# A change to a kernel

A Trainium2 kernel in raw Bass. Each change is traced through the code before it is run; then its result is given, and at the end why.

## The inputs

From the reference program:

~~~python
kernel_name = 'mk_vit_tower_cls_d2_tok_img768_r4_31c7b2'
~~~

The reference program's inputs, by name, type and shape:

~~~text
x: float32 [32, 3, 128, 128]
cls_tok: float32 [1, 1, 192]
L0_tok_a1_n1g: float32 [147]
L0_tok_a1_n1b: float32 [147]
L0_tok_a1_kqvw: float32 [147, 192]
L0_tok_a1_kqvb: float32 [192]
L0_tok_a1_projw: float32 [64, 64]
L0_tok_a1_projb: float32 [64]
L0_tok_a1_n2g: float32 [64]
L0_tok_a1_n2b: float32 [64]
L0_tok_a1_w1: float32 [64, 64]
L0_tok_a1_b1: float32 [64]
L0_tok_a1_w2: float32 [64, 64]
L0_tok_a1_b2: float32 [64]
L0_tok_a1_w: float32 [32, 64]
L0_tok_a2_n1g: float32 [576]
L0_tok_a2_n1b: float32 [576]
L0_tok_a2_kqvw: float32 [576, 192]
L0_tok_a2_kqvb: float32 [192]
L0_tok_a2_projw: float32 [64, 64]
L0_tok_a2_projb: float32 [64]
L0_tok_a2_n2g: float32 [64]
L0_tok_a2_n2b: float32 [64]
L0_tok_a2_w1: float32 [64, 64]
L0_tok_a2_b1: float32 [64]
L0_tok_a2_w2: float32 [64, 64]
L0_tok_a2_b2: float32 [64]
L0_tok_a2_w: float32 [32, 64]
L0_tok_proj_w: float32 [576, 192]
L0_tok_proj_b: float32 [192]
L0_attn_QW_w: float32 [192, 192]
L0_attn_QW_b: float32 [192]
L0_attn_KW_w: float32 [192, 192]
L0_attn_KW_b: float32 [192]
L0_attn_VW_w: float32 [192, 192]
L0_attn_VW_b: float32 [192]
L0_attn_OW_w: float32 [192, 192]
L0_attn_OW_b: float32 [192]
L0_ffn_ln1_g: float32 [192]
L0_ffn_ln1_b: float32 [192]
L0_ffn_qkv_w: float32 [576, 192]
L0_ffn_proj_w: float32 [192, 192]
L0_ffn_proj_b: float32 [192]
L0_ffn_ln2_g: float32 [192]
L0_ffn_ln2_b: float32 [192]
L0_ffn_gate_w: float32 [8, 192]
L0_ffn_gate_b: float32 [8]
L0_ffn_w1: float32 [8, 768, 192]
L0_ffn_b1: float32 [8, 768]
L0_ffn_w2: float32 [8, 192, 768]
L0_ffn_b2: float32 [8, 192]
L1_attn_A_w1: float32 [192, 384]
L1_attn_A_b1: float32 [384]
L1_attn_A_w2: float32 [384, 16]
L1_attn_A_b2: float32 [16]
L1_attn_B_w1: float32 [192, 384]
L1_attn_B_b1: float32 [384]
L1_attn_B_w2: float32 [384, 16]
L1_attn_B_b2: float32 [16]
L1_attn_C_w1: float32 [192, 384]
L1_attn_C_b1: float32 [384]
L1_attn_C_w2: float32 [384, 16]
L1_attn_C_b2: float32 [16]
L1_attn_d_w1: float32 [192, 192]
L1_attn_d_b1: float32 [192]
L1_attn_d_w2: float32 [192, 192]
L1_attn_d_b2: float32 [192]
L1_attn_D_param: float32 [192]
L1_attn_log_dt: float32 [192]
L1_ffn_Wg: float32 [8, 192]
L1_ffn_bg: float32 [8]
L1_ffn_W1: float32 [8, 469, 192]
L1_ffn_W2: float32 [8, 469, 192]
L1_ffn_W3: float32 [8, 192, 469]
~~~

## The kernel

This version passes the check below. Parts that the changes do not touch are left out, as marked.

~~~python
from contextlib import ExitStack
import concourse.bass as bass
from concourse import mybir
from concourse.alu_op_type import AluOpType as ALU
ACT = mybir.ActivationFunctionType
F32 = mybir.dt.float32
I32, U32 = mybir.dt.int32, mybir.dt.uint32
AX_X = mybir.AxisListType.X
PARTS = 128
BANK = 512
IMAGES, CHANNELS, SIDE = 32, 3, 128
EMB, FEATS = 64, 32
EPS = 1e-5
def dram(ap, offset, dims):
    return bass.AP(ap.tensor, offset, [list(d) for d in dims])
def spread(ap, axis, n):
    shape = list(ap.shape)
    return ap.unsqueeze(axis).broadcast_to(shape[:axis] + [n] + shape[axis:])
def wait(eng, sem, n):
    if not isinstance(n, int) or n > 0:
        eng.wait_ge(sem, n)
class Stage:
    def __init__(self, nc, ctx, name):
        self.nc, self.ctx, self.name = nc, ctx, name
    def sbuf(self, name, shape, dtype=F32):
        return self.ctx.enter_context(self.nc.sbuf_tensor(f"{self.name}_{name}", shape, dtype))
    def psum(self):
        return self.ctx.enter_context(self.nc.psum_tensor(f"{self.name}_psum", [PARTS, 8 * BANK], F32))
    def sem(self, name):
        return self.nc.alloc_semaphore(name=f"{self.name}_{name}")
# ... lines 31 to 33 left out
    nc.gpsimd.affine_select(out=ident[:], in_=ident[:], compare_op=ALU.not_equal, fill=1.0, base=0,
                            pattern=[[-1, PARTS]], channel_multiplier=1).then_inc(done, 1)
# ... lines 36 to 64 left out
def performer(nc, name, src, dst, w, first, image=None):
# ... lines 66 to 75 left out
    COLS = 256
    with ExitStack() as ctx:
        st = Stage(nc, ctx, name)
        ps = st.psum()
        ident = st.sbuf("ident", [PARTS, PARTS])
# ... lines 81 to 86 left out
        b2 = st.sbuf("b2", [PARTS, EMB])
# ... lines 88 to 91 left out
        X = [st.sbuf(f"X{p}", [PARTS, 21, 35] if first else [PARTS, 4, dim]) for p in range(2)]
# ... lines 93 to 115 left out
        with ExitStack() as ctx2:
# ... lines 117 to 127 left out
            WB = s2.sbuf("WB", [PARTS, 2 * FEATS])
# ... lines 129 to 181 left out
            def _(act):
                if first:
                    pad.inside(act, s_sent)
                    pad.edges(act)
                    pad.arrived(act)
                act.wait_ge(s_ready, 1)
                for i in range(early):
                    load(act, i, i)
            @block.gpsimd
            def _(pool):
                make_identity(nc, pool, ident, s_id)
# ... lines 193 to 251 left out
        stats = st.sbuf("stats", [PARTS, tiles, 1 if first else 2, 6])
# ... lines 253 to 273 left out
        yT = st.sbuf("yT", [PARTS, tiles // 2, PARTS])
        G = st.sbuf("G", [PARTS, tiles // 2, PARTS])
        O = [st.sbuf(f"O{p}", [PARTS, tiles, EMB]) for p in range(2)]
        BDz = st.sbuf("BDz", [IMAGES, 33 * EMB])
        half = tiles // 2 * PARTS
# ... lines 279 to 295 left out
        def schedule(eng, body):
            for t in range(6):
                body(t, t % 2)
            with eng.Fori(6, steps, 2) as t:
                body(t, 0)
                body(t + 1, 1)
            for t in range(steps, steps + 4):
                body(t, t % 2)
        block = ctx.enter_context(nc.Block())
# ... lines 305 to 326 left out
            def body(t, p):
                if live(t) and not (isinstance(t, int) and t < early):
                    load(sp, t, p)
                if isinstance(t, int) and t == 1:
                    border()
                if live(t - 4):
                    store(t - 4, p)
# ... lines 334 to 368 left out
                        nc.gpsimd.tensor_tensor(out, tail, spread(spread(mv[:, :, 0], 2, 3), 3, 7), ALU.subtract).then_inc(s["tail"], 1)
                        pool.wait_ge(s["tail"], 2 * t + 1)
                        nc.gpsimd.tensor_tensor(hR[:, :, 0:rem], hR[:, :, 0:rem], spread(rstd[:], 2, rem), ALU.mult).then_inc(s["tail"], 1)
# ... lines 372 to 621 left out
DIM, SEQ, HALF = 192, 65, 96
TOKENS = IMAGES * SEQ
TILE, NTILE = 104, 20
def project(nc, src, dst, w, b, cls):
    steps, dim, taps = IMAGES // 2, 576, 9
    ktiles = [(128 * k, 128) for k in range(4)] + [(512, 65)]
    with ExitStack() as ctx:
        st = Stage(nc, ctx, "proj")
        ps = st.psum()
        ident = st.sbuf("ident", [PARTS, PARTS])
        W = st.sbuf("W", [PARTS, 5, DIM])
        DEPTH = 4
        X = [st.sbuf(f"X{p}", [PARTS, dim + 1]) for p in range(DEPTH)]
        XT = st.sbuf("XT", [PARTS, 5, PARTS])
        O = [st.sbuf(f"O{p}", [PARTS, DIM]) for p in range(2)]
        s_w, s_id, s_ones, s_cls = st.sem("w"), st.sem("id"), st.sem("ones"), st.sem("cls")
        s_in = [st.sem(f"in{p}") for p in range(DEPTH)]
        s_out = [st.sem(f"out{p}") for p in range(2)]
        s_t, s_ts, s_t5, s_mm, s_o = st.sem("t"), st.sem("ts"), st.sem("t5"), st.sem("mm"), st.sem("o")
        block = ctx.enter_context(nc.Block())
# ... lines 642 to 666 left out
        def _(pool):
            make_identity(nc, pool, ident, s_id)
            for x in X:
                last = nc.gpsimd.memset(x[:, dim:], 1.0)
            last.then_inc(s_ones, 1)
# ... lines 672 to 693 left out
        def _(act):
            for i in range(steps):
                act.wait_ge(s_t, 5 * i + 4)
                nc.scalar.copy(XT[:, 0:4, :].rearrange("p k c -> p (k c)"), ps[:, 0:BANK]).then_inc(s_ts, 1)
        @block.vector
        def _(dve):
            for i in range(steps):
                dve.wait_ge(s_t, 5 * i + 5)
                nc.vector.tensor_copy(XT[0:EMB + 1, 4, :], ps[0:EMB + 1, BANK:BANK + PARTS]).then_inc(s_t5, 1)
                dve.wait_ge(s_mm, i + 1)
                wait(dve, s_out[i % 2], 16 * (i // 2))
                nc.vector.tensor_copy(O[i % 2][:], ps[:, (2 + i % 2) * BANK:(2 + i % 2) * BANK + DIM]).then_inc(s_o, 1)
# ... lines 706 to 716 left out
HEADS = 12
def attention(nc, name, src, raw, rows, known, stats, w, second):
    HG = 6
    with ExitStack() as ctx:
        st = Stage(nc, ctx, name)
        xT = st.sbuf("xT", [HALF + 1, 2, TOKENS])
        ident = st.sbuf("ident", [PARTS, PARTS])
# ... lines 724 to 729 left out
        with ExitStack() as ctx2:
# ... lines 731 to 739 left out
            COLS, NCH, WB = 416, 5, 4
# ... lines 741 to 830 left out
            def _(dve):
                if second:
                    nc.vector.memset(bpad[:], 0.0).then_inc(s_c, 1)
                nc.vector.memset(oT[HALF:HALF + 1, :, :], 1.0)
                norm.normalise(dve)
                for n, (mat, g_, c) in enumerate(jobs):
                    dve.wait_ge(s_qk, n + 1)
                    nc.vector.tensor_copy((qT, kT)[mat][:, g_, COLS * c:COLS * c + COLS], ps[0:HALF, (WB + n % 4) * BANK:(WB + n % 4) * BANK + COLS]).then_inc(s_e, 1)
        with ExitStack() as ctx2:
# ... lines 840 to 847 left out
            S = s2.sbuf("S", [SEQ, 2, HG, SEQ])
            E = s2.sbuf("E", [SEQ, HEADS, SEQ])
# ... lines 850 to 862 left out
            def schedule(eng, body):
                for t in range(6):
                    body(t, t % 2)
                with eng.Fori(6, IMAGES - 1, 2) as t:
                    body(t, 0)
                    body(t + 1, 1)
                for t in range(IMAGES, IMAGES + 4):
                    body(t, t % 2)
# ... lines 871 to 903 left out
                        nc.vector.scalar_tensor_tensor(oT[0:HALF, :, columns(n)], bA[:, :, 0, :], own[:, 0:1], odd[:], ALU.mult, ALU.add).then_inc(s["sel"], 1)
# ... lines 905 to 912 left out
            def _(act):
                def body(t, p):
# ... lines 915 to 920 left out
                    if live(m):
                        act.wait_ge(s["sub"], m + 1)
                        wait(act, s["p"], m)
                        nc.scalar.activation(E[:].rearrange("p h k -> p (h k)"), S[:].rearrange("p g h k -> p (g h k)"), ACT.Exp,
                                             scale=0.25).then_inc(s["exp"], 1)
# ... lines 926 to 955 left out
        with ExitStack() as ctx2:
            s2 = Stage(nc, ctx2, name + "_last")
            ps = s2.psum()
            s_pr, s_res = s2.sem("pr"), s2.sem("res")
            block = ctx2.enter_context(nc.Block())
            @block.tensor
            def _(pe):
                for i in range(NTILE):
                    wait(pe, s_res, i - 7)
                    for kb in range(2):
                        last = nc.tensor.matmul(ps[0:TILE, (i % 8) * BANK:(i % 8) * BANK + DIM], oT[0:HALF + kb, kb, TILE * i:TILE * i + TILE],
                                                WT[0:HALF + kb, kb, 3, :], start=(kb == 0), stop=(kb == 1))
                    last.then_inc(s_pr, 1)
            @block.vector
            def _(dve):
                for i in range(NTILE):
                    dve.wait_ge(s_pr, i + 1)
                    nc.vector.tensor_tensor(rows[:, i, :], ps[0:TILE, (i % 8) * BANK:(i % 8) * BANK + DIM], rows[:, i, :], ALU.add).then_inc(s_res, 1)
                    if i >= 1:
                        dve.wait_ge(s_res, i)
# ... lines 976 to 982 stand in the diff
    PER = 4
    COPIES = 2 * (NTILE // PER)
    def __init__(self, nc, st, ps, src, rows, xT, ident, xn, affine=None, raw=None, known=None):
        self.nc, self.ps, self.src, self.rows, self.xT, self.ident, self.xn = nc, ps, src, rows, xT, ident, xn
        self.affine, self.raw, self.rounds = affine, raw, 2 if raw is not None else 1
        self.known = known
        self.stats = st.sbuf("norm_stats", [TILE, NTILE, 6]) if known is None or raw is not None else None
# ... lines 990 to 993 left out
        self.loaded, self.gains, self.ident_done, self.consts, self.stat, self.moment, self.root, self.normed, self.in_psum, self.turned = (
            st.sem("norm_" + n) for n in ("loaded", "gains", "ident", "consts", "stat", "moment", "root", "normed", "in_psum", "turned"))
    def load(self, sp):
        if self.src is not None:
            sp.dma_start(self.rows[:], dram(self.src, 0, [(DIM, TILE), (TILE * DIM, NTILE), (1, DIM)])).then_inc(self.loaded, 16)
        if self.affine:
            with self.nc.allow_non_contiguous_dma(reason="columns of the norm's gain and bias"):
                for n in range(2):
                    for kb in range(2):
                        sp.dma_start(self.gb[:, n, kb:kb + 1], dram(self.affine[n], HALF * kb, [(1, HALF), (1, 1)])).then_inc(self.gains, 16)
# ... lines 1004 to 1011 left out
    def normalise(self, dve):
        nc, rows, tmp = self.nc, self.rows, self.tmp
# ... lines 1014 to 1016 left out
        for r in range(self.rounds):
            frm = self.raw if r < self.rounds - 1 else rows
            if r == 0 and self.known is not None:
                stats = self.known
            else:
                stats = self.stats
# ... lines 1023 to 1028 left out
            to = self.xn if r == self.rounds - 1 else rows
            for i in range(NTILE):
                nc.vector.tensor_scalar(to[:, i, :], frm[:, i, :], tmp[:, 0, i:i + 1], self.rstd[:, i:i + 1], ALU.subtract, ALU.mult).then_inc(self.normed, 1)
    def turn(self, pe, then=None):
        for n in range(self.COPIES):
            g, kb = n // 2, n % 2
            wait(pe, self.turned, n - self.BANKS + 1)
# ... lines 1036 to 1040 left out
            last.then_inc(self.in_psum, 1)
# ... lines 1042 to 1045 left out
    def copy(self, act):
        if self.affine:
            act.wait_ge(self.gains, 64)
        for n in range(self.COPIES):
            g, kb = n // 2, n % 2
            act.wait_ge(self.in_psum, n + 1)
            out = self.xT[0:HALF, kb, self.PER * TILE * g:self.PER * TILE * (g + 1)]
            got = self.ps[0:HALF, (1 + n % self.BANKS) * BANK:(1 + n % self.BANKS) * BANK + self.PER * TILE]
            if self.affine:
# ... lines 1055 to 1098 stand in the diff
                    sp.dma_start(W1[0:HALF, :, c:c + wide], dram(w[m + "_w1"], 0, [(wide, HALF), (HALF * wide, 2), (1, wide)])).then_inc(s_w, 16)
# ... lines 1100 to 1146 stand in the diff
            def _(pe):
                pe.wait_ge(norm.ident_done, 2)
                norm.turn(pe)
# ... lines 1150 to 1166 stand in the diff
                    for ft in range(NL1):
                        c0, rows_ = l1(ft)
                        n = NL1 * g + ft
                        wait(pe, s_act, n - 3)
                        for kb in range(2):
                            k = HALF + kb
                            last = nc.tensor.matmul(ps[0:rows_, (n % 4) * BANK:(n % 4) * BANK + GROUP], W1[0:k, kb, c0:c0 + rows_],
                                                    xT[0:k, kb, GROUP * g:GROUP * g + GROUP], start=(kb == 0), stop=(kb == 1))
                        last.then_inc(s_l1, 1)
                    if g >= 1:
                        layer2(g - 1)
                layer2(groups - 1)
            @block.scalar
# ... lines 1180 to 1346 stand in the diff
    ntiles = (slots * TOKENS + PARTS - 1) // PARTS + EXPERTS - 1
    ntiles += ntiles % 2
    hidden = 469 if gated else 768
    fts = [(c, min(PARTS, hidden - c)) for c in range(0, hidden, PARTS)]
    nft = len(fts)
    wide = 2 * hidden if gated else hidden
    cut = hidden if gated else hidden // 2
    with ExitStack() as ctx:
        st = Stage(nc, ctx, name)
# ... lines 1356 to 1358 left out
        ident = st.sbuf("ident", [PARTS, PARTS])
        W1 = st.sbuf("W1", [HALF + 1, 2, EXPERTS, wide])
        W2 = st.sbuf("W2", [PARTS, nft, EXPERTS, DIM])
        B2 = None if gated else st.sbuf("B2", [PARTS, EXPERTS, DIM])
        with ExitStack() as ctx2:
            s2 = Stage(nc, ctx2, name + "_route")
            xT = s2.sbuf("xT", [HALF + 1, 2, TOKENS])
            xn = s2.sbuf("xn", [TILE, NTILE, DIM])
            ps = s2.psum()
            norm = NormedColumns(nc, s2, ps, None, rows, xT, ident, xn, None if gated else (w["lng"], w["lnb"]), known=known)
# ... lines 1369 to 1393 left out
            s_g, s_fill, s_zero, s_gt, s_gts, s_lg, s_cst, s_v, s_oh, s_rank, s_pos, s_exp, s_sc, s_up = (
# ... lines 1395 to 1399 left out
            s_b, s_t, s_e, s_gate = s2.sem("b"), s2.sem("t"), s2.sem("e"), s2.sem("gate")
# ... lines 1401 to 1425 left out
            def _(sp):
# ... lines 1427 to 1430 left out
                def body(e, p):
                    wait(sp, s_t, njobs * (e - 1))
                    sp.sem_inc(s_gate, 1)
                    for part in range(parts1):
                        frm = w["w1"][part]
# ... lines 1436 to 1451 left out
            def _(pool):
# ... lines 1453 to 1460 left out
                nc.gpsimd.affine_select(out=upper[:], in_=upper[:], compare_op=ALU.is_gt, fill=0.0, base=0,
                                        pattern=[[1, TILE]], channel_multiplier=-1).then_inc(s_up, 1)
# ... lines 1463 to 1594 left out
        with ExitStack() as ctx2:
# ... lines 1596 to 1612 left out
            def schedule(eng, body):
                for t in range(4):
                    body(t, t % 2)
                with eng.Fori(4, ntiles - 1, 2) as t:
                    body(t, 0)
                    body(t + 1, 1)
                body(ntiles, 0)
                body(ntiles + 1, 1)
# ... lines 1621 to 1630 left out
                def body(t, p):
                    if live(t):
                        wait(sp, s_xt, t - 1)
                        sp.sem_inc(s_gate, 1)
                        sp.dma_start(X[p][:], dram(xs, t * (PARTS * DIM), [(DIM, PARTS), (1, DIM)])).then_inc(s_in[p], 16)
                    if live(t - 2):
                        sp.wait_ge(s_y, t - 1)
                        sp.sem_inc(s_gate, 1)
                        sp.dma_start(dram(ys, (t - 2) * (PARTS * DIM), [(DIM, PARTS), (1, DIM)]), Y[p][:]).then_inc(s_out[p], 16)
# ... lines 1640 to 1701 left out
            def _(dve):
# ... lines 1703 to 1705 left out
                def body(t, p):
# ... lines 1707 to 1709 left out
                    if live(t):
                        dve.wait_ge(s_xt, t + 1)
                        wait(dve, s_l1, 2 * t)
                        for kb in range(2):
                            got = ps[0:HALF, PARTS * kb:PARTS * kb + PARTS]
# ... lines 1715 to 1743 left out
        with ExitStack() as ctx2:
# ... lines 1745 to 1751 left out
            def _(sp):
                if h_out is not None:
                    for q in range(5):
                        sp.wait_ge(s_v, slots * per * (q + 1))
                        sp.dma_start(dram(h_out, q * per * TILE * DIM, [(DIM, TILE), (TILE * DIM, per), (1, DIM)]), rows[:, per * q:per * q + per, :]).then_inc(s_out, 16)
                    sp.wait_ge(s_out, 80)
            @block.gpsimd
            def _(pool):
                for i in range(NTILE):
                    for k in range(slots):
                        nc.gpsimd.indirect_dma_start(out=Yg[k][:, i, :], out_offset=None, in_=dram(ys, 0, [(DIM, ntiles * PARTS), (1, DIM)]),
                                                     in_offset=bass.IndirectOffsetOnAxis(ap=pos[k][:, i:i + 1], axis=0)).then_inc(s_ga[k][i // per], 16)
            @block.vector
            def _(dve):
                if base is not None:
                    for i in range(NTILE):
                        nc.vector.tensor_tensor(rows[:, i, :], rows[:, i, :], base[:, i, :], ALU.add).then_inc(s_base, 1)
                    dve.wait_ge(s_base, NTILE)
                n = 0
                for q in range(5):
# ... lines 1772 to 1781 left out
                    if stats is not None:
                        dve.wait_ge(s_v, n)
                        for i in range(per * q, per * q + per):
                            nc.vector.bn_stats(stats[:, i, :], rows[:, i, :])
def tower(nc, a, out):
    def scratch(name, shape):
        return nc.dram_tensor(name, shape, F32, kind="Internal").ap()
    def under(prefix, names):
        return {n: a[prefix + n] for n in names}
    xpad = scratch("xpad", [IMAGES, CHANNELS, PAD_ROWS, PAD_COLS])
# ... lines 1792 to 1798 stand in the diff
    ssm_names = [m + s for m in "ABCd" for s in ("_w1", "_b1", "_w2", "_b2")] + ["D_param", "log_dt"]
    first = {"w": {c: (a["L0_attn_" + c.upper() + "W_w"], 0) for c in "qkvo"}, "b": {c: a["L0_attn_" + c.upper() + "W_b"] for c in "qkvo"}}
    second = {"w": {c: (a["L0_ffn_qkv_w"], DIM * i) for i, c in enumerate("qkv")}, "b": {"o": a["L0_ffn_proj_b"]},
              "lng": a["L0_ffn_ln1_g"], "lnb": a["L0_ffn_ln1_b"]}
    second["w"]["o"] = (a["L0_ffn_proj_w"], 0)
# ... lines 1804 to 1812 left out
    with nc.sbuf_tensor("stats_a", [TILE, NTILE, 6], F32) as stats_a, nc.sbuf_tensor("stats_b", [TILE, NTILE, 6], F32) as stats_b, \
            nc.sbuf_tensor("h_b", [TILE, NTILE, DIM], F32) as h_b:
        with nc.sbuf_tensor("h_a", [TILE, NTILE, DIM], F32) as h_a:
            with nc.cleanup_on_exit():
                attention(nc, "at", h0, None, h_a, None, stats_a, first, False)
            with nc.cleanup_on_exit():
                attention(nc, "fa", None, h_a, h_b, stats_a, stats_b, second, True)
# ... lines 1820 to 1826 stand in the diff
    import numpy as np
    from concourse import bacc
    from concourse.bass_utils import run_bass_kernel_spmd
    nc = bacc.Bacc("TRN2", target_bir_lowering=False, num_devices=1)
    arrays = {"in_" + n: np.ascontiguousarray(v) for n, v in inputs.items()}
    a = {n: nc.dram_tensor("in_" + n, v.shape, F32, kind="ExternalInput").ap() for n, v in inputs.items()}
# ... lines 1833 to 1835 left out
~~~

## The check

Each version is built for the chip and then run in the instruction-level simulator with its race detector on. The run must end, and the outputs must be finite and agree with the reference within bounds. A version can fail by a data race, a semaphore race, a deadlock, NaN or inf, wrong values, a read of memory that it has not written, or a refusal by the build. The simulator fills memory that was never written with NaN and refuses most reads of bytes that still belong to an earlier tile. The race detector takes semaphore waits and drains, with what follows from them, as order. Queue order serves between TensorE's matmuls and transposes, except in the row-tile case below; on another engine it does not order a compute instruction's write after an earlier compute instruction's read, whatever the distance. It also counts as data races, when nothing orders them, two engines on one PSUM bank and 32-partition quadrant, reads included; two matmuls from different row tiles of one tiling mode into one bank and quadrant; and two Pool instructions in which different Q7 cores both read or both write the same 16 partitions, the cores being counted from each operand's start partition. A wait on an engine's compute instruction covers its earlier compute instructions. Most reads of SBUF or PSUM bytes last written under another tensor's name are refused, padding included.

## Change 1, to the kernel above

~~~diff
--- before.py
+++ after.py
@@ -976,7 +976,6 @@
                         nc.vector.bn_stats(stats[:, i - 1, :], rows[:, i - 1, :])
                 dve.wait_ge(s_res, NTILE)
                 nc.vector.bn_stats(stats[:, NTILE - 1, :], rows[:, NTILE - 1, :])
-CHUNK, NCHUNK, LANES = 64, 3, TOKENS // 2
 STATE = 16
 class NormedColumns:
     BANKS = 2
@@ -1055,44 +1054,61 @@
                 self.nc.scalar.activation(out, got, ACT.Identity, scale=self.gb[:, 0, kb:kb + 1], bias=self.gb[:, 1, kb:kb + 1]).then_inc(self.turned, 1)
             else:
                 self.nc.scalar.copy(out, got).then_inc(self.turned, 1)
-def state_space(nc, name, rows, known, stats, abc, w):
+def state_space(nc, name, rows, known, stats, gains, bandc, w):
     GROUP = 4 * SEQ
     groups = TOKENS // GROUP
     NL1 = 11
+    SPAN = SEQ + 1
+    COLS = IMAGES * SPAN
+    HCOLS = COLS // 2
+    NCH = DIM // 8
+    UNITS = 2 * NCH
+    QUAD = 4 * SPAN
+    CLAMP = 7.8e13
+    OFF = 200.0
+    NEWEST = 3
+    def tokens(t):
+        return t.rearrange("p (i c) -> p i c", c=SPAN)[:, :, 1:SPAN]
     with ExitStack() as ctx:
         st = Stage(nc, ctx, name)
-        delta = st.sbuf("delta", [PARTS, NCHUNK, LANES])
-        u = st.sbuf("u", [PARTS, NCHUNK, LANES])
-        dt = st.sbuf("dt", [PARTS, NCHUNK])
-        mdt = st.sbuf("mdt", [PARTS, NCHUNK])
         ident = st.sbuf("ident", [PARTS, PARTS])
-        diag = st.sbuf("diag", [PARTS, NCHUNK, PARTS])
+        ST = st.sbuf("ST", [HALF + STATE, 2, COLS])
+        EW = st.sbuf("EW", [HALF + STATE, NCH, PARTS])
+        SEL = st.sbuf("SEL", [PARTS, 4, 32])
+        brep = st.sbuf("brep", [PARTS, COLS])
+        crep = st.sbuf("crep", [PARTS, COLS])
+        yT = st.sbuf("yT", [HALF, 2, TOKENS])
+        s_rep = st.sem("rep")
         with ExitStack() as ctx2:
             s2 = Stage(nc, ctx2, name + "_mlp")
             xT = s2.sbuf("xT", [HALF + 1, 2, TOKENS])
             W1 = s2.sbuf("W1", [HALF + 1, 2, 1344])
-            W2 = s2.sbuf("W2", [PARTS, 9, HALF])
+            W2 = s2.sbuf("W2", [PARTS, 3, 3, STATE])
             W2d = s2.sbuf("W2d", [HALF, 2, DIM])
-            b2 = s2.sbuf("b2", [HALF, 1])
-            b2d = s2.sbuf("b2d", [PARTS, NCHUNK])
-            Dc = s2.sbuf("D", [PARTS, NCHUNK])
-            ldt = s2.sbuf("ldt", [PARTS, NCHUNK])
+            b2 = s2.sbuf("b2", [PARTS, 1])
+            b2d = s2.sbuf("b2d", [HALF, 2])
+            dt = s2.sbuf("dt", [HALF, 2])
+            ldt = s2.sbuf("ldt", [HALF, 2])
+            dtr = s2.sbuf("dtr", [HALF + STATE, DIM])
+            Db = s2.sbuf("Db", [TILE, DIM])
+            R8 = s2.sbuf("R8", [PARTS, 8])
             hid = [s2.sbuf(f"hid{p}", [PARTS, NL1, GROUP]) for p in range(2)]
-            ABC = s2.sbuf("ABC", [HALF, TOKENS])
+            BC = s2.sbuf("BC", [32 + STATE, COLS])
+            ratio = s2.sbuf("ratio", [HALF, 2, TOKENS])
+            G = s2.sbuf("G", [HALF, 2, COLS])
             xn = s2.sbuf("xn", [TILE, NTILE, DIM])
             ps = s2.psum()
             norm = NormedColumns(nc, s2, ps, None, rows, xT, ident, xn, known=known)
-            s_w, s_z, s_l1, s_act, s_l2, s_e2, s_u, s_abc, s_dt, s_dg, s_c = (
-                s2.sem(n) for n in ("w", "z", "l1", "act", "l2", "e2", "u", "abc", "dt", "dg", "c"))
+            s_w, s_l1, s_act, s_l2, s_e2, s_sc, s_dt, s_c, s_edge, s_one, s_dtr, s_sel, s_exp, s_cl, s_ln, s_gain, s_skip = (
+                s2.sem(n) for n in ("w", "l1", "act", "l2", "e2", "sc", "dt", "c", "edge", "one", "dtr", "sel", "exp", "cl", "ln", "gain", "skip"))
             block = ctx2.enter_context(nc.Block())
-            NB2 = 6
-            wload = [0]
+            NB2, NL2 = 5, 5
+            slots = (("B", 0, 3), ("C", 1, 6), ("A", 3, 0))
             @block.sync
             def _(sp):
                 ctx2.enter_context(nc.allow_non_contiguous_dma(reason="columns of biases"))
                 norm.load(sp)
                 n = 0
-                sp.wait_ge(s_z, 1)
                 c = 0
                 for m in "ABCd":
                     wide = DIM if m == "d" else 2 * DIM
@@ -1100,47 +1116,70 @@
                     sp.dma_start(W1[HALF:HALF + 1, 1, c:c + wide], dram(w[m + "_b1"], 0, [(wide, 1), (1, wide)])).then_inc(s_w, 16)
                     c += wide
                     n += 2
-                for i, m in enumerate("ABC"):
-                    sp.dma_start(W2[:, 3 * i:3 * i + 3, 32 * i:32 * i + STATE], dram(w[m + "_w2"], 0, [(STATE, PARTS), (PARTS * STATE, 3), (1, STATE)])).then_inc(s_w, 16)
-                    sp.dma_start(b2[32 * i:32 * i + STATE, :], dram(w[m + "_b2"], 0, [(1, STATE), (1, 1)])).then_inc(s_w, 16)
+                for i, (m, slot, _) in enumerate(slots):
+                    sp.dma_start(W2[:, i, :, :], dram(w[m + "_w2"], 0, [(STATE, PARTS), (PARTS * STATE, 3), (1, STATE)])).then_inc(s_w, 16)
+                    sp.dma_start(b2[32 * slot:32 * slot + STATE, :], dram(w[m + "_b2"], 0, [(1, STATE), (1, 1)])).then_inc(s_w, 16)
                     n += 2
                 sp.dma_start(W2d[:], dram(w["d_w2"], 0, [(DIM, HALF), (HALF * DIM, 2), (1, DIM)])).then_inc(s_w, 16)
-                n += 1
-                for half in range(2):
-                    p = slice(CHUNK * half, CHUNK * half + CHUNK)
-                    for to, frm in ((b2d, "d_b2"), (Dc, "D_param"), (ldt, "log_dt")):
-                        sp.dma_start(to[p, :].unsqueeze(2), dram(w[frm], 0, [(1, CHUNK), (CHUNK, NCHUNK), (1, 1)])).then_inc(s_w, 16)
-                        n += 1
+                for to, frm in ((b2d, "d_b2"), (ldt, "log_dt")):
+                    sp.dma_start(to[:].unsqueeze(2), dram(w[frm], 0, [(1, HALF), (HALF, 2), (1, 1)])).then_inc(s_w, 16)
+                sp.dma_start(dtr[HALF:HALF + STATE, :], dram(w["log_dt"], 0, [(0, STATE), (1, DIM)])).then_inc(s_w, 16)
+                sp.dma_start(Db[:], dram(w["D_param"], 0, [(0, TILE), (1, DIM)])).then_inc(s_w, 16)
+                n += 5
                 sp.wait_ge(s_w, 16 * n)
                 sp.sem_inc(s_c, 1)
-                sp.wait_ge(norm.turned, norm.COPIES)
-                for half in range(2):
-                    for c in range(NCHUNK):
-                        d = c * CHUNK
-                        while d < (c + 1) * CHUNK:
-                            kb, r = divmod(d, HALF)
-                            k = min((c + 1) * CHUNK - d, HALF - r)
-                            p0 = CHUNK * half + d - c * CHUNK
-                            sp.dma_start(u[p0:p0 + k, c, :], xT[r:r + k, kb, LANES * half:LANES * half + LANES]).then_inc(s_u, 16)
-                            d += k
                 sp.wait_ge(s_e2, NB2 * groups)
-                for i in range(3):
-                    sp.dma_start(dram(abc, i * STATE * TOKENS, [(TOKENS, STATE), (1, TOKENS)]), ABC[32 * i:32 * i + STATE, :]).then_inc(s_abc, 16)
-                sp.wait_ge(s_abc, 48)
-                sp.wait_ge(s_u, 16 * 8)
+                for i in range(2):
+                    sp.dma_start(dram(bandc, i * STATE * COLS, [(COLS, STATE), (1, COLS)]), BC[32 * i:32 * i + STATE, :]).then_inc(s_sc, 16)
+                sp.wait_ge(s_sc, 32)
+                for i, rep in enumerate((brep, crep)):
+                    sp.dma_start(rep[:], dram(bandc, i * STATE * COLS, [(COLS, STATE), (0, 8), (1, COLS)])).then_inc(s_rep, 16)
+                for kb in range(2):
+                    sp.wait_ge(s_gain, kb + 1)
+                    sp.dma_start(dram(gains, kb * HALF * COLS, [(COLS, HALF), (1, COLS)]), G[:, kb, :]).then_inc(s_sc, 16)
+                sp.wait_ge(s_sc, 64)
             @block.gpsimd
             def _(pool):
-                nc.gpsimd.memset(W2[:], 0.0).then_inc(s_z, 1)
                 norm.constants(pool)
                 norm.roots(pool)
+                nc.gpsimd.memset(EW[0:HALF, :, :], 0.0).then_inc(s_one, 1)
+                pool.wait_ge(s_one, 1)
+                for kb in range(2):
+                    hot = EW[0:HALF, NCH // 2 * kb:NCH // 2 * (kb + 1), :].rearrange("p j (n r) -> p j n r", r=8)
+                    nc.gpsimd.affine_select(out=hot, in_=hot, compare_op=ALU.not_equal, fill=-1.0, base=0,
+                                            pattern=[[-8, NCH // 2], [0, STATE], [-1, 8]], channel_multiplier=1).then_inc(s_one, 1)
+                nc.gpsimd.memset(G[:].rearrange("p k (i c) -> p k i c", c=SPAN)[:, :, :, 0:1], 0.0).then_inc(s_edge, 1)
+                nc.gpsimd.memset(ST[0:HALF].rearrange("p k (i c) -> p k i c", c=SPAN)[:, :, :, 0:1], OFF).then_inc(s_edge, 1)
+                nc.gpsimd.memset(ST[HALF:HALF + STATE].rearrange("p k (i c) -> p k i c", c=SPAN)[:, :, :, 0:1], 0.0).then_inc(s_edge, 1)
+                nc.gpsimd.memset(BC[:].rearrange("p (i c) -> p i c", c=SPAN)[:, :, 0:1], 0.0).then_inc(s_edge, 1)
             @block.vector
             def _(dve):
                 norm.normalise(dve)
+                dve.wait_ge(norm.ident_done, 2)
+                nc.vector.memset(SEL[:], 0.0).then_inc(s_sel, 1)
+                nc.vector.reduce_sum(R8[:], ident[:].rearrange("p (n r) -> p r n", r=8), axis=AX_X).then_inc(s_sel, 1)
+                dve.wait_ge(s_sel, 2)
+                for q in range(4):
+                    nc.vector.tensor_copy(SEL[:, q, 8 * q:8 * q + 8], R8[:]).then_inc(s_sel, 1)
                 dve.wait_ge(s_dt, 1)
-                nc.vector.tensor_scalar(mdt[:], dt[:], -1.0, None, ALU.mult)
-                dve.wait_ge(norm.ident_done, 2)
-                for c in range(NCHUNK):
-                    nc.vector.tensor_scalar(diag[:, c, :], ident[:], Dc[:, c:c + 1], None, ALU.mult).then_inc(s_dg, 1)
+                nc.vector.tensor_scalar(dtr[HALF:HALF + STATE, :], dtr[HALF:HALF + STATE, :], -1.0, None, ALU.mult).then_inc(s_dtr, 1)
+                dve.wait_ge(s_dtr, 1)
+                nc.vector.tensor_tensor(EW[HALF:HALF + STATE, :, :].rearrange("p j (n r) -> p j n r", r=8),
+                                        spread(dtr[HALF:HALF + STATE, :].rearrange("p (j r) -> p j r", r=8), 2, STATE),
+                                        spread(spread(ident[HALF:HALF + STATE, HALF:HALF + STATE], 1, NCH), 3, 8), ALU.mult).then_inc(s_dtr, 1)
+                dve.wait_ge(norm.in_psum, norm.COPIES)
+                dve.wait_ge(s_c, 1)
+                nc.vector.tensor_tensor(xn[:], xn[:], spread(Db[:], 1, NTILE), ALU.mult).then_inc(s_skip, 1)
+                dve.wait_ge(s_skip, 1)
+                nc.vector.tensor_tensor(rows[:], rows[:], xn[:], ALU.add).then_inc(s_skip, 1)
+                dve.wait_ge(norm.turned, norm.COPIES)
+                dve.wait_ge(s_edge, 4)
+                for kb in range(2):
+                    dve.wait_ge(s_exp, kb + 1)
+                    nc.vector.tensor_scalar(ratio[:, kb, :], ratio[:, kb, :], CLAMP, None, ALU.min).then_inc(s_cl, 1)
+                    dve.wait_ge(s_cl, kb + 1)
+                    nc.vector.scalar_tensor_tensor(tokens(G[:, kb, :]), ratio[:, kb, :].rearrange("p (i c) -> p i c", c=SEQ), dt[:, kb:kb + 1],
+                                                   xT[0:HALF, kb, :].rearrange("p (i c) -> p i c", c=SEQ), ALU.mult, ALU.mult).then_inc(s_gain, 1)
             def l1(ft):
                 return (PARTS * ft, PARTS) if ft < 9 else (9 * PARTS + HALF * (ft - 9), HALF)
             @block.tensor
@@ -1150,17 +1189,17 @@
                 pe.wait_ge(norm.turned, norm.COPIES)
                 pe.wait_ge(s_c, 1)
                 def layer2(g):
-                    half = g // (groups // 2)
                     pe.wait_ge(s_act, NL1 * (g + 1))
                     wait(pe, s_e2, NB2 * g)
-                    for ft in range(9):
-                        last = nc.tensor.matmul(ps[0:HALF, 4 * BANK:4 * BANK + GROUP], W2[:, ft, :], hid[g % 2][:, ft, :],
-                                                start=(ft == 0), stop=(ft == 8))
-                    last.then_inc(s_l2, 1)
-                    p = slice(CHUNK * half, CHUNK * half + CHUNK)
-                    for c in range(NCHUNK):
+                    for k in range(3):
+                        for i, (_, slot, ft) in enumerate(slots):
+                            last = nc.tensor.matmul(ps[32 * slot:32 * slot + STATE, 4 * BANK:4 * BANK + GROUP], W2[:, i, k, :], hid[g % 2][:, ft + k, :],
+                                                    start=(k == 0), stop=(k == 2))
+                            if k == 2:
+                                last.then_inc(s_l2, 1)
+                    for mb in range(2):
                         for kb in range(2):
-                            last = nc.tensor.matmul(ps[p, (5 + c) * BANK:(5 + c) * BANK + GROUP], W2d[:, kb, CHUNK * c:CHUNK * c + CHUNK],
+                            last = nc.tensor.matmul(ps[0:HALF, (5 + mb) * BANK:(5 + mb) * BANK + GROUP], W2d[:, kb, HALF * mb:HALF * mb + HALF],
                                                     hid[g % 2][0:HALF, 9 + kb, :], start=(kb == 0), stop=(kb == 1))
                         last.then_inc(s_l2, 1)
                 for g in range(groups):
@@ -1180,167 +1219,158 @@
             def _(act):
                 norm.copy(act)
                 act.wait_ge(s_c, 1)
-                nc.scalar.activation(dt[:], ldt[:], ACT.Exp).then_inc(s_dt, 1)
+                nc.scalar.activation(dt[:], ldt[:], ACT.Exp)
+                nc.scalar.activation(dtr[HALF:HALF + STATE, :], dtr[HALF:HALF + STATE, :], ACT.Exp).then_inc(s_dt, 1)
+                act.wait_ge(s_edge, 4)
                 def evacuate2(g):
-                    half = g // (groups // 2)
-                    cols = slice(GROUP * g, GROUP * g + GROUP)
-                    act.wait_ge(s_l2, 4 * g + 1)
-                    for i in range(3):
-                        p = slice(32 * i, 32 * i + STATE)
-                        nc.scalar.activation(ABC[p, cols], ps[p, 4 * BANK:4 * BANK + GROUP], ACT.Abs if i == 0 else ACT.Identity,
-                                             bias=b2[p, 0:1]).then_inc(s_e2, 1)
-                    p = slice(CHUNK * half, CHUNK * half + CHUNK)
-                    here = slice(GROUP * (g % (groups // 2)), GROUP * (g % (groups // 2) + 1))
-                    for c in range(NCHUNK):
-                        act.wait_ge(s_l2, 4 * g + 2 + c)
-                        nc.scalar.activation(delta[p, c, here], ps[p, (5 + c) * BANK:(5 + c) * BANK + GROUP], ACT.Identity,
-                                             bias=b2d[p, c:c + 1]).then_inc(s_e2, 1)
+                    act.wait_ge(s_l2, NL2 * g + 3)
+                    def here(t):
+                        return t.rearrange("p (i c) -> p i c", c=SPAN)[:, 4 * g:4 * g + 4, 1:SPAN]
+                    for i, (_, slot, _) in enumerate(slots):
+                        p = slice(32 * slot, 32 * slot + STATE)
+                        got = ps[p, 4 * BANK:4 * BANK + GROUP].rearrange("p (i c) -> p i c", c=SEQ)
+                        if i < 2:
+                            nc.scalar.activation(here(BC[p, :]), got, ACT.Identity, bias=b2[p, 0:1]).then_inc(s_e2, 1)
+                        else:
+                            nc.scalar.activation(ST[p].rearrange("p k (i c) -> p k i c", c=SPAN)[:, :, 4 * g:4 * g + 4, 1:SPAN], spread(got, 1, 2),
+                                                 ACT.Abs, bias=b2[p, 0:1]).then_inc(s_e2, 1)
+                    for mb in range(2):
+                        act.wait_ge(s_l2, NL2 * g + 4 + mb)
+                        nc.scalar.activation(ratio[:, mb, GROUP * g:GROUP * (g + 1)], ps[0:HALF, (5 + mb) * BANK:(5 + mb) * BANK + GROUP], ACT.Identity,
+                                             bias=b2d[:, mb:mb + 1]).then_inc(s_e2, 1)
                 for g in range(groups):
                     for ft in range(NL1):
                         _, rows_ = l1(ft)
                         n = NL1 * g + ft
                         act.wait_ge(s_l1, n + 1)
                         if g >= 2 and ft == 0:
-                            act.wait_ge(s_l2, 4 * (g - 1))
+                            act.wait_ge(s_l2, NL2 * (g - 1))
                         nc.scalar.activation(hid[g % 2][0:rows_, ft, :], ps[0:rows_, (n % 4) * BANK:(n % 4) * BANK + GROUP],
                                              ACT.Silu).then_inc(s_act, 1)
                     if g >= 1:
                         evacuate2(g - 1)
                 evacuate2(groups - 1)
                 act.wait_ge(s_e2, NB2 * groups)
-                nc.scalar.activation(delta[:].rearrange("p c t -> p (c t)"), delta[:].rearrange("p c t -> p (c t)"), ACT.Sigmoid)
+                for kb in range(2):
+                    nc.scalar.activation(ratio[:, kb, :], ratio[:, kb, :], ACT.Exp, scale=-1.0).then_inc(s_exp, 1)
+                for kb in range(2):
+                    act.wait_ge(s_cl, kb + 1)
+                    nc.scalar.activation(tokens(ST[0:HALF, kb, :]), ratio[:, kb, :].rearrange("p (i c) -> p i c", c=SEQ), ACT.Ln, bias=1.0).then_inc(s_ln, 1)
         with ExitStack() as ctx2:
             s2 = Stage(nc, ctx2, name + "_scan")
             ps = s2.psum()
-            bc = [s2.sbuf(f"bc{p}", [PARTS, 3, LANES]) for p in range(2)]
-            gain = s2.sbuf("gain", [PARTS, NCHUNK, LANES])
-            dA = [s2.sbuf(f"dA{p}", [PARTS, LANES]) for p in range(2)]
-            wb = [s2.sbuf(f"wb{p}", [PARTS, LANES]) for p in range(2)]
-            coef = [s2.sbuf(f"coef{p}", [PARTS, LANES]) for p in range(2)]
-            inp = [s2.sbuf(f"inp{p}", [PARTS, LANES]) for p in range(2)]
-            S = [s2.sbuf(f"S{p}", [PARTS, LANES]) for p in range(2)]
-            prod = [s2.sbuf(f"prod{p}", [PARTS, LANES]) for p in range(2)]
-            s_bc = [s2.sem(f"bc{p}") for p in range(2)]
-            s_g, s_d0, s_da, s_w, s_wd, s_coef, s_inp, s_scan, s_prod, s_acc, s_ys, s_t, s_res, s_ld = (
-                s2.sem(n) for n in ("g", "d0", "da", "w", "wd", "coef", "inp", "scan", "prod", "acc", "ys", "t", "res", "ld"))
-            yS = gain
-            def pieces(c):
-                at = c * LANES
-                while at < (c + 1) * LANES:
-                    to = min((c + 1) * LANES, (at // BANK + 1) * BANK)
-                    yield at, to
-                    at = to
-            def schedule(eng, body, tail=0):
-                for n in range(4):
-                    body(n, n % 2)
-                with eng.Fori(4, STATE, 2) as n:
-                    body(n, 0)
-                    body(n + 1, 1)
+            grep = [s2.sbuf(f"grep{p}", [PARTS, HCOLS]) for p in range(NEWEST)]
+            X = [s2.sbuf(f"X{p}", [PARTS, HCOLS]) for p in range(2)]
+            S = [s2.sbuf(f"S{p}", [PARTS, HCOLS]) for p in range(2)]
+            prod = [s2.sbuf(f"prod{p}", [PARTS, HCOLS]) for p in range(2)]
+            yS = s2.sbuf("yS", [PARTS, UNITS // 4, 4 * SEQ])
+            s_gr = [s2.sem(f"gr{p}") for p in range(NEWEST)]
+            s_e, s_coef, s_x, s_scan, s_prod, s_acc, s_ev, s_lay, s_ld = (
+                s2.sem(n) for n in ("e", "coef", "x", "scan", "prod", "acc", "ev", "lay", "ld"))
+            E = [ps[:, 3 * p * BANK:3 * p * BANK + HCOLS] for p in range(2)]
+            Y = [ps[:, (6 + p) * BANK:(6 + p) * BANK + QUAD] for p in range(2)]
+            def unit(n):
+                h, j = divmod(n, NCH)
+                return h, j, slice(HCOLS * h, HCOLS * (h + 1))
             block = ctx2.enter_context(nc.Block())
             @block.sync
             def _(sp):
-                def body(n, p):
-                    wait(sp, s_prod, 3 * (n - 1))
+                def lay_out(e):
+                    h, q = divmod(e, NCH // 4)
+                    sp.wait_ge(s_ev, e + 1)
+                    for g in range(4):
+                        at = 4 * SEQ * (4 * h + g)
+                        sp.dma_start(yT[32 * (q % 3):32 * (q % 3) + 32, q // 3, at:at + 4 * SEQ], yS[32 * g:32 * g + 32, e, :]).then_inc(s_lay, 16)
+                for n in range(UNITS):
+                    h, j, _ = unit(n)
+                    wait(sp, s_x, n - NEWEST + 1)
                     sp.sem_inc(s_ld, 1)
-                    for i in range(3):
-                        sp.dma_start(bc[p][:, i, :], dram(abc, (i * STATE + n) * TOKENS, [(LANES, 2), (0, CHUNK), (1, LANES)])).then_inc(s_bc[p], 16)
-                schedule(sp, body)
-            def loaded(eng, n, p):
-                eng.wait_ge(s_bc[p], 48 * (n - p + 2) // 2 if isinstance(n, int) else (n - p) * 24 + 48)
+                    sp.dma_start(grep[n % NEWEST][:], dram(gains, 8 * j * COLS + HCOLS * h, [(0, STATE), (COLS, 8), (1, HCOLS)])).then_inc(s_gr[n % NEWEST], 16)
+                    if n % 4 == 1 and n >= 9:
+                        lay_out((n - 9) // 4)
+                for e in range(UNITS // 4 - 2, UNITS // 4):
+                    lay_out(e)
+                sp.wait_ge(s_lay, 16 * UNITS)
+            @block.gpsimd
+            def _(pool):
+                pool.wait_ge(s_rep, 32)
+                for n in range(UNITS):
+                    _, _, cols = unit(n)
+                    pool.wait_ge(s_scan, n + 1)
+                    wait(pool, s_acc, n - 1)
+                    nc.gpsimd.tensor_tensor(prod[n % 2][:], S[n % 2][:], crep[:, cols], ALU.mult).then_inc(s_prod, 1)
+            @block.vector
+            def _(dve):
+                dve.wait_ge(s_rep, 32)
+                def inputs(n):
+                    _, _, cols = unit(n)
+                    dve.wait_ge(s_gr[n % NEWEST], 16 * (n // NEWEST + 1))
+                    wait(dve, s_scan, n - 1)
+                    nc.vector.tensor_tensor(X[n % 2][:], grep[n % NEWEST][:], brep[:, cols], ALU.mult).then_inc(s_x, 1)
+                inputs(0)
+                for n in range(UNITS):
+                    dve.wait_ge(s_coef, n + 1)
+                    dve.wait_ge(s_x, n + 1)
+                    wait(dve, s_prod, n - 1)
+                    nc.vector.tensor_tensor_scan(S[n % 2][:], X[n % 2][:], E[n % 2], 0.0, ALU.add, ALU.mult).then_inc(s_scan, 1)
+                    if n + 1 < UNITS:
+                        inputs(n + 1)
             @block.scalar
             def _(act):
-                def body(n, p):
-                    loaded(act, n, p)
-                    for c in range(NCHUNK):
-                        j = 3 * n + c
-                        q = (3 * p + c) % 2
-                        wait(act, s_inp, j - 1)
-                        nc.scalar.activation(dA[q][:], bc[p][:, 0, :], ACT.Exp, scale=mdt[:, c:c + 1]).then_inc(s_da, 1)
-                schedule(act, body)
-                act.wait_ge(s_acc, 3 * STATE)
-                for c in range(NCHUNK):
-                    nc.scalar.copy(yS[:, c, :], ps[:, LANES * c:LANES * c + LANES]).then_inc(s_ys, 1)
-            @block.gpsimd
-            def _(pool):
-                def prods(j, p, q):
-                    pool.wait_ge(s_scan, j + 1)
-                    wait(pool, s_acc, j - 1)
-                    nc.gpsimd.tensor_tensor(prod[q][:], S[q][:], bc[p][:, 2, :], ALU.mult).then_inc(s_prod, 1)
-                pool.wait_ge(s_g, 5)
-                def body(n, p):
-                    loaded(pool, n, p)
-                    for c in range(NCHUNK):
-                        j = 3 * n + c
-                        q = (3 * p + c) % 2
-                        if c < NCHUNK - 1:
-                            wait(pool, s_inp, j - 1)
-                            nc.gpsimd.tensor_tensor(wb[q][:], gain[:, c, :], bc[p][:, 1, :], ALU.mult).then_inc(s_w, 1)
-                        if not isinstance(n, int) or j >= 1:
-                            prods(j - 1, p if c else 1 - p, 1 - q)
-                schedule(pool, body)
-                prods(3 * STATE - 1, 1, (3 * STATE - 1) % 2)
+                def evacuate(e):
+                    act.wait_ge(s_acc, 4 * (e + 1))
+                    nc.scalar.copy(yS[:, e, :].rearrange("p (i c) -> p i c", c=SEQ), tokens(Y[e % 2])).then_inc(s_ev, 1)
+                for n in range(UNITS):
+                    act.wait_ge(s_e, n + 1)
+                    nc.scalar.activation(E[n % 2], E[n % 2], ACT.Exp).then_inc(s_coef, 1)
+                    if n % 4 == 2 and n >= 6:
+                        evacuate((n - 6) // 4)
+                evacuate(UNITS // 4 - 1)
+            @block.tensor
+            def _(pe):
+                def exponents(n):
+                    h, j, _ = unit(n)
+                    wait(pe, s_scan, n - 1)
+                    for a in range(0, HCOLS, BANK):
+                        b = min(a + BANK, HCOLS)
+                        last = nc.tensor.matmul(E[n % 2][:, a:b], EW[:, j, :], ST[:, j // (NCH // 2), HCOLS * h + a:HCOLS * h + b], start=True, stop=True)
+                    last.then_inc(s_e, 1)
+                exponents(0)
+                exponents(1)
+                for n in range(UNITS):
+                    if n + 2 < UNITS:
+                        exponents(n + 2)
+                    e, k = divmod(n, 4)
+                    pe.wait_ge(s_prod, n + 1)
+                    if k == 0:
+                        wait(pe, s_ev, e - 1)
+                    for g in range(4):
+                        last = nc.tensor.matmul(Y[e % 2][32 * g:32 * g + 32, :], SEL[:, k, :], prod[n % 2][:, QUAD * g:QUAD * (g + 1)],
+                                                start=(k == 0), stop=(k == 3))
+                    last.then_inc(s_acc, 1)
+        with ExitStack() as ctx2:
+            s2 = Stage(nc, ctx2, name + "_last")
+            ps = s2.psum()
+            s_t, s_res = s2.sem("t"), s2.sem("res")
+            block = ctx2.enter_context(nc.Block())
+            @block.tensor
+            def _(pe):
+                for i in range(NTILE):
+                    wait(pe, s_res, i - 7)
+                    for kb in range(2):
+                        c = (i % 8) * BANK + HALF * kb
+                        last = nc.tensor.transpose(ps[0:TILE, c:c + HALF], yT[:, kb, TILE * i:TILE * i + TILE], ident[0:HALF, 0:HALF])
+                    last.then_inc(s_t, 1)
             @block.vector
             def _(dve):
-                nc.vector.tensor_scalar(gain[:], delta[:], -1.0, 1.0, ALU.mult, ALU.add).then_inc(s_g, 1)
-                dve.wait_ge(s_g, 1)
-                nc.vector.tensor_tensor(gain[:], gain[:], u[:], ALU.mult).then_inc(s_g, 1)
-                dve.wait_ge(s_g, 2)
-                for c in range(NCHUNK):
-                    nc.vector.tensor_scalar(gain[:, c, :], gain[:, c, :], dt[:, c:c + 1], None, ALU.mult).then_inc(s_g, 1)
-                nc.vector.memset(delta[:].rearrange("p c (b l) -> p (c b) l", l=SEQ)[:, :, 0:1], 0.0).then_inc(s_d0, 1)
-                dve.wait_ge(s_d0, 1)
-                def body(n, p):
-                    for c in range(NCHUNK):
-                        j = 3 * n + c
-                        q = (3 * p + c) % 2
-                        dve.wait_ge(s_da, j + 1)
-                        wait(dve, s_scan, j - 1)
-                        nc.vector.tensor_tensor(coef[q][:], delta[:, c, :], dA[q][:], ALU.mult).then_inc(s_coef, 1)
-                        if c < NCHUNK - 1:
-                            dve.wait_ge(s_w, (NCHUNK - 1) * n + c + 1)
-                        else:
-                            loaded(dve, n, p)
-                            nc.vector.tensor_tensor(wb[q][:], gain[:, c, :], bc[p][:, 1, :], ALU.mult).then_inc(s_wd, 1)
-                            dve.wait_ge(s_wd, n + 1)
-                        nc.vector.tensor_tensor(inp[q][:], wb[q][:], dA[q][:], ALU.mult).then_inc(s_inp, 1)
-                        dve.wait_ge(s_coef, j + 1)
-                        dve.wait_ge(s_inp, j + 1)
-                        wait(dve, s_prod, j - 1)
-                        nc.vector.tensor_tensor_scan(S[q][:], coef[q][:], inp[q][:], 0.0, ALU.mult, ALU.add).then_inc(s_scan, 1)
-                schedule(dve, body)
-                for t in range(10):
-                    dve.wait_ge(s_t, t + 1)
-                    out = rows[:, t::10, :].rearrange("p h (c d) -> p c h d", c=NCHUNK)
-                    nc.vector.tensor_tensor(out, ps[0:TILE, (t % 8) * BANK:(t % 8) * BANK + 384].rearrange("p (c h d) -> p c h d", c=NCHUNK, h=2),
-                                            out, ALU.add).then_inc(s_res, 1)
-                    dve.wait_ge(s_res, t + 1)
-                    for i in (t, t + 10):
-                        nc.vector.bn_stats(stats[:, i, :], rows[:, i, :])
-            @block.tensor
-            def _(pe):
-                begun = set()
-                for c in range(NCHUNK):
-                    for a, b in pieces(c):
-                        nc.tensor.matmul(ps[:, a:b], diag[:, c, :], u[:, c, a - LANES * c:b - LANES * c], start=(a // BANK not in begun),
-                                         stop=True, skip_group_check=True)
-                        begun.add(a // BANK)
-                def body(n, p):
-                    for c in range(NCHUNK):
-                        j = 3 * n + c
-                        q = (3 * p + c) % 2
-                        pe.wait_ge(s_prod, j + 1)
-                        for a, b in pieces(c):
-                            last = nc.tensor.matmul(ps[:, a:b], ident[:], prod[q][:, a - LANES * c:b - LANES * c], start=False, stop=True,
-                                                    skip_group_check=True)
-                        last.then_inc(s_acc, 1)
-                schedule(pe, body)
-                pe.wait_ge(s_ys, 3)
-                for t in range(10):
-                    wait(pe, s_res, t - 7)
-                    for c in range(NCHUNK):
-                        last = nc.tensor.transpose(ps[0:TILE, (t % 8) * BANK + PARTS * c:(t % 8) * BANK + PARTS * c + PARTS],
-                                                   yS[:, c, TILE * t:TILE * t + TILE], ident[:])
-                    last.then_inc(s_t, 1)
+                for i in range(NTILE):
+                    dve.wait_ge(s_t, i + 1)
+                    nc.vector.tensor_tensor(rows[:, i, :], ps[0:TILE, (i % 8) * BANK:(i % 8) * BANK + DIM], rows[:, i, :], ALU.add).then_inc(s_res, 1)
+                    if i >= 1:
+                        dve.wait_ge(s_res, i)
+                        nc.vector.bn_stats(stats[:, i - 1, :], rows[:, i - 1, :])
+                dve.wait_ge(s_res, NTILE)
+                nc.vector.bn_stats(stats[:, NTILE - 1, :], rows[:, NTILE - 1, :])
 EXPERTS = 8
 def experts(nc, name, rows, base, h_out, known, stats, xs, ys, w, gated):
     slots = 1 if gated else 2
@@ -1792,7 +1822,8 @@
     t1 = scratch("t1", [IMAGES, 33, 33, EMB])
     t2 = scratch("t2", [IMAGES, 17, 17, EMB])
     h0 = scratch("h0", [TOKENS, DIM])
-    abc = scratch("abc", [48, TOKENS])
+    gains = scratch("gains", [DIM, IMAGES * (SEQ + 1)])
+    bandc = scratch("bandc", [2 * STATE, IMAGES * (SEQ + 1)])
     xs = scratch("xs", [5120, DIM])
     ys = scratch("ys", [5120, DIM])
     performer_names = ("n1g", "n1b", "kqvw", "kqvb", "projw", "projb", "n2g", "n2b", "w1", "b1", "w2", "b2", "w")
@@ -1820,7 +1851,7 @@
             with nc.cleanup_on_exit():
                 experts(nc, "moe", h_b, h_a, None, stats_b, stats_a, xs, ys, moe, False)
         with nc.cleanup_on_exit():
-            state_space(nc, "ssm", h_b, stats_a, stats_b, abc, under("L1_attn_", ssm_names))
+            state_space(nc, "ssm", h_b, stats_a, stats_b, gains, bandc, under("L1_attn_", ssm_names))
         with nc.cleanup_on_exit():
             experts(nc, "glu", h_b, None, out, stats_b, None, xs, ys, glu, True)
 def kernel(**inputs):
~~~

### Trace

1. Hunks in order.
 - `CHUNK, NCHUNK, LANES` are deleted.
 - The signature takes `gains, bandc`, with COLS = 32*66 = 2112, HCOLS = 1056, NCH = 24, UNITS = 48, QUAD = 264. New outer buffers are ST, EW, SEL, brep, crep, yT, s_rep. The MLP stage gains BC, ratio, G, dtr, Db, R8.
 - sync: new weight loads, `bandc`/`gains` stores, replicated loads on s_rep.
 - gpsimd: EW one-hots and edge memsets. vector: SEL, EW tail rows, skip term, clamp, G.
 - tensor `layer2`: bank 4 in quadrants 0, 1, 3, and banks 5, 6. scalar: `evacuate2`, Exp, Ln.
 - Scan block rewritten: E in banks 0-2 and 3-5, Y in banks 6, 7. New `_last` block.
 - `tower`: scratch `gains`, `bandc`, and the call.

2. Space. Outer bytes per partition: ST 16896, EW 12288, SEL and ident 1024, brep and crep 16896, yT 16640, plus h_b and stats 16320, about 80 KB. MLP: xT 16640, W1 10752, hid 22880, BC 8448, ratio 16640, G 16896, xn 15360, and about 4 KB of small ones, about 112 KB. About 192 KB against about 212,800 bytes; the scan stage is smaller.

3. Does the algebra hold? Before: state = σ·dA·state + (1-σ)·u·dt·B·dA. Now `tensor_tensor_scan(S, X, E, 0.0, ALU.add, ALU.mult)` gives (state + X)·E. E = exp(-ln(1+r) - dt·|A|) = σ·dA with r = exp(-delta), and X = r·dt·u·B. Since (1-σ)/σ = r, the two agree. At the edge column ST is OFF = 200, so E = exp(-200), zero in fp32, and the state resets; X there is 0. The old reset zeroed only the coefficient at the first token, and the new first token gets (0 + X)·E, the same. The skip D·xn is added to rows before the scan.

4. EW layout. `pattern=[[-8, 12], [0, 16], [-1, 8]], channel_multiplier=1` fills -1 where p = 8j + r. The tail is `dtr` (negated) times `ident[96:112, 96:112]`, so column n*8+r takes -dt[8j+r] on state n. All 112 partitions are written. `grep` dims `[(0,16),(COLS,8),...]` and `brep` dims `[(COLS,16),(0,8),...]` both put state n, channel r at partition 8n + r.

5. MLP counters. Loads: 8 + 6 + 5 = 19, each counted in n. `layer2` increments s_l2 three times and twice, NL2 = 5; `evacuate2` waits 5g+3, then 5g+4+mb, and increments s_e2 five times. For g = 2 the hid reuse wait is 5, when layer2(0) is done. For g = 7 the last s_l2 is 40 and s_e2 reaches 40 = NB2*groups. Slot A uses ft 0-2, B 3-5, C 6-8, matching "ABCd".

6. Do three interleaved start groups in bank 4 clear each other? Outputs start at partitions 0, 32, 96, M = 16, hence separate quadrants; by the Trainium skill's PSUM page a start clears one bank in the written quadrants only. ACT reads bank 4 only after the third increment.

7. Pool cores. `memset(ST[HALF:HALF + STATE]...)` starts at partition 96, so core 0 writes partitions 96-111, while norm.roots or the identity may use core 6 there. Is that ordered? `pool.wait_ge(s_one, 1)` follows the EW memset, and a wait covers earlier instructions. After it every other Pool write lies in partitions 0-95 from start 0. Closed.

8. Edges and in-place steps. ACT waits `s_edge` 4 before writing BC and ST; DVE waits it before G. The bandc store waits s_e2, the gains store s_gain, so both inherit the edge order. All 2112 columns of the stored rows are therefore written. ratio: ACT Exp, s_exp, DVE clamp, s_cl, then ACT Ln and DVE both only read. xn is overwritten after `norm.in_psum` reaches COPIES; PE's turn follows normalise, which also orders the DVE write of rows behind its own earlier reads. The turn's own wait is among omitted lines. dt has no increment, but the dtr activation behind it carries s_dt.

9. DMA semaphores. s_sc: wait 32 comes before any gains store starts, and 64 is the full sum. s_rep: two loads, waited at 32 by DVE and Pool in the next block; their targets live in the outer stage, so crossing the block end overwrites nothing.

10. Scan by hand.
 - Unit 0: grep[0], inputs(0) sets s_x 1; exponents(0) writes E[0]; ACT waits s_e 1; the scan waits s_coef 1.
 - Unit 2: exponents wait s_scan 1, so scan 0 has left E[0]; inputs(2) waits s_scan 1; the scan waits s_prod 1; Pool waits s_acc 1.
 - Load 3 into grep[0] waits s_x 1, and DVE waits s_gr[0] at 32.
 - Unit 47: load waits s_x 45, meaning inputs(44), the last user of slot 2. grep semaphores are per slot.
 - Every reuse distance is matched.

11. Y banks. e = 2 begins with s_ev ≥ 1, when bank 6 has been copied. The four g groups stay open over k = 0..3 but occupy one quadrant each. A 264-column slice fits the bank. ACT reads bank 6 only after s_acc 4(e+1), while PE writes bank 7.

12. Deadlock? At n = 9 sync blocks on s_ev 1 after issuing load 9. evacuate(0) runs at ACT n = 6, needing exponents(6), hence scan 4, and s_acc 4; only loads up to 6 are needed. Later: lay_out(e) sits at n = 4e+9, evacuation at 4e+6. Evacuations at n = 6..46 cover e = 0..10, then 11; lay-outs at 9..45 cover 0..9, then 10 and 11. s_lay totals 12*4*16 = 768 = 16*UNITS.

13. Layout out. yS row 32g + 8k + r is channel 32q + 8k + r, images 16h + 4g onward; `yT[32*(q%3)..., q//3, at]` with at = 260(4h+g) matches, and all 96 x 2 x 2080 are written. `_last` transposes 104 columns into 96-wide halves, rows are added from one PSUM operand, and s_res precedes each bn_stats.

14. Operand legality. Scan takes one PSUM input, Pool touches SBUF only, ACT writes fp32 to PSUM, engine starts are 0, 32 or 96, and the EW product's inputs both start at 96. The group check on quadrant-split groups and a bias of 1.0 rest on behaviour not printed.

15. Forecast: no fault was met. The riskiest new access is the core-0 memset of ST partitions 96-111, closed by `pool.wait_ge(s_one, 1)`; next is the in-place Exp over E, closed by `wait(pe, s_scan, n - 1)`. A pass is expected, with some doubt left for the build.

Verdict before the run: it passes the check (chance of passing: 82 in 100).

### Result

The version produced NaN or inf.

~~~text
NonfiniteError: dt.float32@ssm_mlp_ratio_set:[[4160, 96], [1, 2080]]_acted has 92130 nonfinite elements, 46.13882211538461%
~~~

## Trying a fix

The message names an activation result, `ratio` of the MLP stage: row pitch 4160 is 2 * 2080, and 96 by 2080 is one `kb` slice. 92130 of its 199680 elements, 46.14 percent, are nonfinite. The new line `nc.scalar.activation(ratio[:, kb, :], ratio[:, kb, :], ACT.Exp, scale=-1.0)` is the likely writer: exp(-delta) exceeds fp32 once delta falls below about -88.7. The DVE clamp at 7.8e13 waits for `s_exp`, so it comes after the overflow. The old `ACT.Sigmoid` was bounded. A repair must bound the exponent before Exp. ln(7.8e13) is about 31.988, so a limit of 31.98 keeps the intended ceiling. DVE is the place, because it already holds the clamp and `s_cl`. The other new Exp over `E` has exponents of at most zero, so it needs none.

~~~diff
--- before.py
+++ after.py
@@ -1065,5 +1065,5 @@
     UNITS = 2 * NCH
     QUAD = 4 * SPAN
-    CLAMP = 7.8e13
+    CLAMP = 31.98
     OFF = 200.0
     NEWEST = 3
@@ -1176,7 +1176,8 @@
                 dve.wait_ge(s_edge, 4)
                 for kb in range(2):
+                    dve.wait_ge(s_e2, NB2 * groups)
+                    nc.vector.tensor_scalar(ratio[:, kb, :], ratio[:, kb, :], -1.0, CLAMP, ALU.mult, ALU.min).then_inc(s_cl, 1)
+                for kb in range(2):
                     dve.wait_ge(s_exp, kb + 1)
-                    nc.vector.tensor_scalar(ratio[:, kb, :], ratio[:, kb, :], CLAMP, None, ALU.min).then_inc(s_cl, 1)
-                    dve.wait_ge(s_cl, kb + 1)
                     nc.vector.scalar_tensor_tensor(tokens(G[:, kb, :]), ratio[:, kb, :].rearrange("p (i c) -> p i c", c=SEQ), dt[:, kb:kb + 1],
                                                    xT[0:HALF, kb, :].rearrange("p (i c) -> p i c", c=SEQ), ALU.mult, ALU.mult).then_inc(s_gain, 1)
@@ -1253,7 +1254,8 @@
                 act.wait_ge(s_e2, NB2 * groups)
                 for kb in range(2):
-                    nc.scalar.activation(ratio[:, kb, :], ratio[:, kb, :], ACT.Exp, scale=-1.0).then_inc(s_exp, 1)
+                    act.wait_ge(s_cl, kb + 1)
+                    nc.scalar.activation(ratio[:, kb, :], ratio[:, kb, :], ACT.Exp).then_inc(s_exp, 1)
                 for kb in range(2):
-                    act.wait_ge(s_cl, kb + 1)
+                    act.wait_ge(s_exp, kb + 1)
                     nc.scalar.activation(tokens(ST[0:HALF, kb, :]), ratio[:, kb, :].rearrange("p (i c) -> p i c", c=SEQ), ACT.Ln, bias=1.0).then_inc(s_ln, 1)
         with ExitStack() as ctx2:
~~~

DVE waits for all 40 `s_e2` increments, stores min(-delta, 31.98), and only then does ACT exponentiate, to at most about 7.8e13. `s_cl` orders Exp behind DVE, and `s_exp` orders both Ln and the gain product behind Exp. DVE's earlier waits need nothing from Exp, so no cycle arises, and no space is added. The main doubt is a second fault in the scan or the last block, which the simulator likely never reached. Chance of passing: 82 in 100.

The patched version passed the check.

The pass confirms that bounding the exponent before Exp cures the fault; the patched version was not run on a chip. The change's design stays, but Exp now waits for a vector pass. Clamping each group after `evacuate2`, still before Exp, should also do (not run). "The other new Exp over `E`" is false as a count: `dtr` also gets a new Exp, of `log_dt`, which stayed unbounded and passed. No run tested a hunk alone.

## Why change 1 failed

The check fails a version by NaN or inf, and the message shows that this applies to an activation's result on the way to the output. A later `ALU.min` therefore cannot excuse an inf. Before the change, Sigmoid's range protected these lines.

A chip would likely be unharmed (not run). The Trainium skill's ScalarE page says exp overflows far positive; whether to a finite value or inf, `min` would give 7.8e13 before Ln and G read it.

The trace in hindsight. Step 3 went wrong. It set r = exp(-delta) and closed on "Since (1-σ)/σ = r, the two agree", which is exact algebra with no range check.

Step 8 visited the very lines, "ratio: ACT Exp, s_exp, DVE clamp, s_cl", and tested only their order. It never asked what value stands in `ratio` between `s_exp` and `s_cl`.

The printed code gave the hint. `CLAMP = 7.8e13` is about e^32, so -delta beyond 32 was expected, and nothing in `evacuate2` (Identity plus a bias) stops it short of 88.7. Delta's actual size is not printed, so the overflow could be suspected, not counted.

Step 15 therefore ranked the wrong risks: the `ST` memset and the in-place Exp over E are both ordered, and both stand unchanged in the patched version. Step 14's list of engine starts omits 64, where `Y[e % 2][32 * g:32 * g + 32, :]` begins at g = 2; that is a legal quadrant start and has no part in the failure.

To carry over. When a change replaces a bounded function such as Sigmoid by Exp followed by a clamp, check the range of the Exp's input: a clamp on its output comes too late where an inf on the way already fails the check.
